# A change to a kernel

A Trainium2 kernel in raw Bass. Each change is traced through the code before it is run; then its result is given, and at the end why.

## The inputs

From the reference program:

~~~python
kernel_name = 'mk_xattn_ffn_d2_seqx_r8_34d2ea'
~~~

The reference program's inputs, by name, type and shape:

~~~text
x: float32 [4, 512, 128]
ctx_1024: float32 [4, 77, 128]
L0_xattn_w_q: float32 [128, 128]
L0_xattn_b_q: float32 [128]
L0_xattn_w_k: float32 [128, 128]
L0_xattn_b_k: float32 [128]
L0_xattn_w_v: float32 [128, 128]
L0_xattn_b_v: float32 [128]
L0_xattn_w_o: float32 [128, 128]
L0_xattn_b_o: float32 [128]
L0_ffn_w_gate: float32 [512, 128]
L0_ffn_w_up: float32 [512, 128]
L0_ffn_w_down: float32 [128, 512]
L1_xattn_Wq: float32 [128, 128]
L1_xattn_bq: float32 [128]
L1_xattn_Wk: float32 [128, 128]
L1_xattn_bk: float32 [128]
L1_xattn_Wv: float32 [128, 128]
L1_xattn_bv: float32 [128]
L1_xattn_Wo: float32 [128, 128]
L1_xattn_bo: float32 [128]
L1_ffn_W_fc: float32 [512, 128]
L1_ffn_b_fc: float32 [512]
L1_ffn_A_fc: float32 [16, 128]
L1_ffn_B_fc: float32 [512, 16]
L1_ffn_W_proj: float32 [128, 512]
L1_ffn_b_proj: float32 [128]
L1_ffn_A_proj: float32 [16, 512]
L1_ffn_B_proj: float32 [128, 16]
~~~

## The kernel

This version passes the check below. Parts that the changes do not touch are left out, as marked.

~~~python
from contextlib import ExitStack
import concourse.bass as bass
from concourse import mybir
F32 = mybir.dt.float32
BF16 = mybir.dt.bfloat16
ALU = mybir.AluOpType
ACT = mybir.ActivationFunctionType
X = mybir.AxisListType.X
RMAX = bass.bass_isa.ReduceOp.max
RADD = bass.bass_isa.ReduceOp.add
B, S, D = 4, 512, 128
CTX = 77
H = 16
DH = D // H
FF = 512
FC = FF // D
RANK = 16
P = 128
TILES = B * S // P
TPB = S // P
HC = 4
NCH = H // HC
SC = HC * CTX
HJ = H * CTX
VW = DH + 1
WC = -(-HJ // P)
WH = 3
TURN = 4
NT = -(-WC // TURN)
# ... lines 30 to 35 left out
ROUND = 12582912.0
TAKEN = -float(2 ** 120)
ISQ = float(DH) ** -0.5
# ... lines 39 to 51 left out
    for name, width in parts:
# ... lines 53 to 55 left out
PA_W = _lay(PA, ("ident", P), ("hmask", H), ("bq0", 1), ("bk0", 1), ("bv0", 1), ("vmask", WC * WH), ("wq0", D), ("wk0", D), ("wv0", D), ("wo0", D),
            ("ctx", B * CTX))
PB_W = _lay(PB, ("gate", FF), ("up", FF), ("down", FF))
PC_W = _lay(PC, ("wq1", D), ("wk1", D), ("wv1", D), ("wo1", D), ("bq1", 1), ("bk1", 1), ("bv1", 1), ("bfc", FC), ("fc", FF),
# ... lines 60 to 69 stand in the diff
    return 0 <= c + AT[stage] < TILES
class Step:
    def __init__(self, c, j=None):
        self.c, self.j = c, j
    def has(self, stage):
        return has(stage, self.c)
    def plus(self, fixed, per_pair):
        return fixed if self.j is None or per_pair == 0 else self.j * per_pair + fixed
    def done(self, tile, per_tile=1, more=0):
        return self.plus(per_tile * tile + more, 2 * per_tile)
    def loaded(self, tile):
        return self.plus(16 * (tile // 2 + 1), 16)
    def pairs(self, g, per_pair=1, more=0):
        return self.plus(per_pair * g + more, per_pair)
    def batch(self, tile):
        if self.j is None:
            return tile // TPB
# ... lines 87 to 93 stand in the diff
        self.fixed = {"setup0": setup0, "setup1": setup1}
        self.names = names
    def users(self, key):
# ... lines 97 to 99 left out
    def turn(self, step, name, back=0):
# ... lines 101 to 103 left out
        before = sum(len(self.users(k)) for k in ORDER[:ORDER.index(key)])
# ... lines 105 to 109 left out
    def take(self, pe, step, name):
        n, per_pair = self.turn(step, name)
        n -= len(self.tensors) - 1
        if n > 0:
            pe.wait_ge(self.out, step.plus(n, per_pair))
        return self.slot(step, name)
# ... lines 116 to 119 left out
    def landed(self, eng, step, name, back=0):
        n, per_pair = self.turn(step, name, back)
        eng.wait_ge(self.out, step.plus(n + 1, per_pair))
    def used(self, eng, step, name, back=0):
        n, per_pair = self.turn(step, name, back)
        eng.wait_ge(self.full, step.plus(n + 1, per_pair))
def build(nc, x, pa, pb, pc, rows, r16, out):
    with ExitStack() as ctx:
        def sb(name, shape, dt=F32):
            return ctx.enter_context(nc.sbuf_tensor(name, shape, dt))
        def sem(name):
            return ctx.enter_context(nc.semaphore(name))
        pa_s, pb_s, pc_s = sb("pa_s", [P, PA_W]), sb("pb_s", [P, PB_W]), sb("pc_s", [P, PC_W])
        row_s, r16_s = sb("row_s", [1, ROW_W]), sb("r16_s", [RANK, R16_W])
        def part(name):
            for tensor, table in ((pa_s, PA), (pb_s, PB), (pc_s, PC), (row_s, ROW), (r16_s, R16)):
                if name in table:
                    return tensor[:, table[name][0]:table[name][1]]
        ident = part("ident")
# ... lines 139 to 146 left out
        gateQ, upQ, downQ = (sb(n, [P, FF], BF16) for n in ("gateQ", "upQ", "downQ"))
        fcW, projW = sb("fcW", [P, FF]), sb("projW", [P, FF])
        KT = [sb(f"KT{l}", [P, B * CTX]) for l in range(2)]
        KB = [sb(f"KB{l}", [P, B * HJ]) for l in range(2)]
# ... lines 151 to 164 stand in the diff
        osb = {k: sb(f"osb_{k}", [P, H * VW]) for k in "ec"}
        rden = {k: sb(f"rden_{k}", [P, 2, H]) for k in "ec"}
        on = {k: sb(f"on_{k}", [P, D]) for k in "ec"}
        oT = {k: sb(f"oT_{k}", [P, P]) for k in "ec"}
        x1, x2, x2keep, x3 = (sb(n, [P, 2, D]) for n in ("x1", "x2", "x2keep", "x3"))
        amax = sb("amax", [P, 2, 4])
        actA = sb("actA", [P, 2])
        yq, yqT = sb("yq", [P, P]), sb("yqT", [P, P], BF16)
        cub = sb("cub", [P, 3])
        relu_g, up_s, prod, hid = (sb(n, [P, FF]) for n in ("relu_g", "up_s", "prod", "hid"))
        hmax = sb("hmax", [P, 2, 4])
        hA, osc = sb("hA", [P, 2]), sb("osc", [P, 2])
        hq, hqT = sb("hq", [P, FF]), sb("hqT", [P, FF], BF16)
        s1 = [sb(f"s1_{i}", [P, HJ]) for i in range(2)]
# ... lines 179 to 185 left out
        pa_in, pb_in, pc_in, row_in, r16_in = (sem(n) for n in ("pa_in", "pb_in", "pc_in", "row_in", "r16_in"))
        consts_set, kb_ready, ctx3_ready = sem("consts_set"), sem("kb_ready"), sem("ctx3_ready")
        w_summed, w_totalled, w_chain, w_ready = (sem(n) for n in ("w_summed", "w_totalled", "w_chain", "w_ready"))
        x_in, x2_kept = [sem("x_in_even"), sem("x_in_odd")], [sem("x2_kept_even"), sem("x2_kept_odd")]
        y_stored = sem("y_stored")
# ... lines 191 to 197 stand in the diff
        actA_ready, yq_ready, cub_chain, cub_ready = (sem(n) for n in ("actA_ready", "yq_ready", "cub_chain", "cub_ready"))
        prod_ready, hid_ready, hA_ready, hq_ready = (sem(n) for n in ("prod_ready", "hid_ready", "hA_ready", "hq_ready"))
        top_ready, sm1_ready, e1_ready, mask_ready, p1_ready = (
            sem(n) for n in ("top_ready", "sm1_ready", "e1_ready", "mask_ready", "p1_ready"))
        banks = [ctx.enter_context(nc.psum_tensor(f"bank{i}", [P, 512], F32)) for i in range(8)]
# ... lines 203 to 215 stand in the diff
        def values_of(layer):
# ... lines 217 to 223 stand in the diff
                    step_(Step(c, j))
            for c in range(LOOP[0] + 2 * LOOPS, LAST + 1):
                step_(Step(c))
# ... lines 227 to 229 left out
        def _(dve):
# ... lines 231 to 238 left out
                def out(self, ins):
                    self.n += 1
                    ins.then_inc(self.sem, 1)
                    return self.n
                def wait(self, n):
                    dve.wait_ge(self.sem, n)
            def ln_stats(own, step, k, src, tile):
                par = tile % 2
                if tile >= 2:
                    dve.wait_ge(ln[k]["normed"], step.done(tile - 1))
                n = own.out(dve.bn_stats(stats[k][:, par, :], src))
                own.wait(n)
                dve.bn_aggr(mv[k][:, par, :], stats[k][:, par, :]).then_inc(ln[k]["stats"], 1)
            def a_stats(own, step):
# ... lines 253 to 269 stand in the diff
                par = f % 2
                a_ = amax[:, par, :]
                dve.wait_ge(ln["f"]["centred"], step.done(f + 1))
                n = own.out(dve.tensor_reduce(a_[:, 0:1], cen["f"][:, par, :], X, ALU.max, apply_absolute_value=True))
                dve.wait_ge(ln["f"]["normed"], step.done(f + 1))
# ... lines 275 to 283 left out
            def d_hidden_scale(own, step):
# ... lines 285 to 296 left out
                osc_made = own.out(dve.tensor_tensor(osc[:, par:par + 1], h_[:, 2:3], wscale[:, 2:3], ALU.mult))
# ... lines 298 to 300 left out
            def d_residual(own, step, osc_made):
                d = step.c + AT["D"]
                par = d % 2
# ... lines 304 to 314 stand in the diff
                ln_stats(own, step, "n", x3[:, n % 2, :], n)
            def top_rounds(own, step):
                par = step.c % 2
# ... lines 318 to 335 left out
            def step_(step):
                c = step.c
                own = Own(step)
                if c >= FIRST + 2:
# ... lines 340 to 346 stand in the diff
                        dve.sem_inc(gate, 1)
                        dve.wait_ge(sm1_ready, step.done(c - 1))
# ... lines 349 to 356 stand in the diff
                    "C": {"c_recip": lambda: recip(step, "c")},
                    "N": {"n_stats": lambda: n_stats(own, step)},
                }
# ... lines 360 to 402 left out
            def round_weights(chain):
# ... lines 404 to 414 left out
                for i, (name, where, user) in enumerate((("fc", g, "lora_fc"), ("proj", u, "lora_proj"))):
# ... lines 416 to 425 left out
                    dve.scalar_tensor_tensor((fcW, projW)[i][:, :], product[:, :], LORA_SCALE, tmp, ALU.mult, ALU.add)\
                       .then_inc(where.out, 1)
            dve.wait_ge(pa_in, 16)
            s.landed(dve, setup0, "keys0")
# ... lines 430 to 436 stand in the diff
            block_keys(1, 0)
            mask_values(1, setup1)
            middle_and_end(dve, step_)
        @block.gpsimd
        def _(pool):
            def norm(step, k, src, tile, turn=None, back=1):
                par = tile % 2
                pool.wait_ge(ln[k]["stats"], step.done(tile + 1))
                if k == "f" and tile >= 2:
                    pool.wait_ge(yq_ready, step.done(tile - 1))
                pool.tensor_tensor(cen[k][:, par, :], src, mv[k][:, par, 0:1].to_broadcast([P, D]), ALU.subtract)\
                    .then_inc(ln[k]["centred"], 1)
                pool.tensor_tensor(ve[k][:, :], mv[k][:, par, 1:2], eps[:, :], ALU.add).then_inc(ln[k]["chain"], 1)
                if turn is None:
                    pool.wait_ge(ln[k]["chain"], step.done(tile + 1))
                    pool.tensor_tensor(rstd[k][:, par:par + 1], ve[k][:, :], mhalf[:, :], ALU.pow)\
                        .then_inc(ln[k]["normed"], 1)
                    return
                pool.wait_ge(ln[k]["chain"], step.done(tile, 2, 1))
                pool.tensor_tensor(rstd[k][:, par:par + 1], ve[k][:, :], mhalf[:, :], ALU.pow)\
# ... lines 457 to 463 stand in the diff
            def heads_out(step, k, tile):
                pool.wait_ge(rden_ready[k], step.done(tile + 1))
                if tile >= 1:
                    m.used(pool, step, f"{k}_oT", back=1)
                pool.tensor_tensor(heads(on[k][:, :], DH), heads(osb[k][:, :], VW)[:, :, 0:DH],
# ... lines 469 to 477 stand in the diff
                        pool.wait_ge(e1_ready, step.done(p))
                    pool.tensor_tensor(heads(sm1[:, :]), heads(s1[p % 2][:, :]),
                                       top[:, p % 2, :, 0, 0:1].to_broadcast([P, H, CTX]), ALU.subtract)\
                        .then_inc(sm1_ready, 1)
                if step.has("A"):
                    norm(step, "a", xin[:, a % 2, :], a, "a_xT")
                if step.has("C"):
                    pool.wait_ge(e1_ready, step.done(p + 1))
                    pool.wait_ge(mask_ready, step.done(p + 1))
# ... lines 487 to 492 stand in the diff
                        pool.wait_ge(w_chain, 5)
                    if f >= 1:
                        pool.wait_ge(hA_ready, step.done(f))
# ... lines 496 to 501 left out
                    u.landed(pool, step, "f_u")
                    pool.tensor_tensor(prod[:, :], relu_g[:, :], up_s[:, :], ALU.mult).then_inc(prod_ready, 1)
                    if f >= 1:
# ... lines 505 to 525 stand in the diff
                                   part("hmask").unsqueeze(2).to_broadcast([P, H, CTX]), ALU.mult).then_inc(kb_ready, 1)
# ... lines 527 to 533 stand in the diff
            s.landed(pool, setup1, "keys1")
            for b in range(1, B):
                block_keys(0, b)
# ... lines 537 to 539 left out
        def _(act):
            def keys_values(layer, setup, bias):
                keys = s.see(act, setup, f"keys{layer}")
                act.activation(KT[layer][:, :], keys[:, 0:B * CTX], ACT.Identity, bias=bias).then_inc(s.out, 1)
                act.activation(values_of(layer)[:, :, :, DH], part("vmask").unsqueeze(1).to_broadcast([P, B, WC * WH]),
# ... lines 545 to 554 stand in the diff
                def heads_out(k, tile):
                    if tile >= 1:
                        act.wait_ge(on_ready[k], step.done(tile))
                        act.sem_inc(gate, 1)
                    out(o, f"{k}_o", osb[k][:, :], width=H * VW)
                if step.has("C"):
                    act.wait_ge(top_ready, step.done(p + 1, H))
                    if p >= 1:
                        act.wait_ge(p1_ready, step.done(p))
# ... lines 564 to 588 stand in the diff
                        for k in range(2 * i, 2 * i + 2):
                            ins = act.activation(hT[:, k, :], product[:, k % 2 * 2 * P:(k % 2 + 1) * 2 * P], ACT.Gelu,
                                                 bias=part("bfc")[:, k:k + 1])
                        ins.then_inc(where.out, 1)
# ... lines 593 to 609 stand in the diff
                        act.wait_ge(y_stored, step.pairs(gg, 16))
                        act.sem_inc(gate, 1)
# ... lines 612 to 657 stand in the diff
        def _(pe):
            def keys_values(layer, setup):
                keys = s.take(pe, setup, f"keys{layer}")
# ... lines 661 to 673 left out
            def transpose(step, name, src):
                dst = m.take(pe, step, name)
                pe.transpose(dst[:, 0:P], src, ident).then_inc(m.full, 1)
            def project(step, name, k, w):
# ... lines 678 to 689 stand in the diff
                    ins = pe.transpose(dst[:, n % TURN * P:(n % TURN + 1) * P], src[:, start(n):start(n) + P], ident)
                ins.then_inc(t.full, 1)
            def weigh(step, k, layer, tile, i):
                b = step.batch(tile)
                dst = o.take(pe, step, f"{k}_o") if i == 0 else o.slot(step, f"{k}_o")
                t.landed(pe, step, f"{k}_t{i}")
                for n in range(i * TURN, min((i + 1) * TURN, WC)):
                    heads_ = (first_head(n), first_head(n) + WH) if n else (0, H)
                    ins = pe.matmul(dst[:, heads_[0] * VW:heads_[1] * VW], pT[k][:, n * P:(n + 1) * P],
                                    V[layer][:, bass.ds(b * VB_W + place(n) * WH * VW, (heads_[1] - heads_[0]) * VW)],
                                    start=(n == 0), stop=(n == WC - 1))
                if i == NT - 1:
                    ins.then_inc(o.full, 1)
            def residual(step, name, k, w, bias, x):
                dst = m.take(pe, step, name)[:, 0:D]
                m.landed(pe, step, f"{k}_oT")
                pe.matmul(dst, oT[k][:, :], part(w), start=True, stop=False)
# ... lines 707 to 727 stand in the diff
                        dst = where.take(pe, step, name)
                        for k in range(2 * i, 2 * i + 2):
# ... lines 730 to 761 stand in the diff
                                      start=(k == 0), stop=False)
# ... lines 763 to 814 stand in the diff
            pe.matmul(g.take(pe, setup1, "lora_fc")[:, :], part("afc"), part("bfcT"), start=True, stop=True)\
              .then_inc(g.full, 1)
            dst = u.take(pe, setup1, "lora_proj")
            for k in range(FC):
                ins = pe.matmul(dst[:, k * D:(k + 1) * D], part("aproj")[:, k * P:(k + 1) * P], part("bprojT"),
                                start=True, stop=True)
            ins.then_inc(u.full, 1)
            middle_and_end(pe, step_)
        @block.sync
        def _(sp):
            x_t = x.rearrange("(t p) d -> t p d", p=P)
# ... lines 826 to 842 stand in the diff
                    sp.wait_ge(dve_step[(c - 1) % 2], dve_counts[standing_for(c - 1)])
# ... lines 844 to 853 stand in the diff
            sp.dma_start(pb_s[:, :], pb).then_inc(pb_in, 16)
            sp.dma_start(pc_s[:, :], pc).then_inc(pc_in, 16)
            sp.dma_start(r16_s[:, :], r16).then_inc(r16_in, 16)
# ... lines 857 to 864 stand in the diff
    from concourse.bass_utils import run_bass_kernel_spmd
    w = {k: np.asarray(v) for k, v in w.items()}
# ... lines 867 to 872 left out
    ident = np.eye(P, dtype=dt)
# ... lines 874 to 899 left out
~~~

## The check

Each version is built for the chip and then run in the instruction-level simulator with its race detector on. The run must end, and the outputs must be finite and agree with the reference within bounds. A version can fail by a data race, a semaphore race, a deadlock, NaN or inf, wrong values, a read of memory that it has not written, or a refusal by the build. The simulator fills memory that was never written with NaN and refuses most reads of bytes that still belong to an earlier tile.

## Change 1, to the kernel above

~~~diff
--- before.py
+++ after.py
@@ -60,10 +60,10 @@
             ("proj", FF))
 ROW_W = _lay(ROW, ("bo0", D), ("bo1", D), ("bproj", D))
 R16_W = _lay(R16, ("afc", D), ("bfcT", FF), ("aproj", FF), ("bprojT", D))
-AT = {"A": 3, "E": 2, "F": 1, "D": 1, "T": 0, "C": -1, "N": -1}
+AT = {"L": 4, "A": 3, "E": 2, "F": 2, "D": 2, "Q": 1, "T": 0, "C": -1, "N": -1}
 FIRST, LAST = -AT["A"], TILES + 1
 LOOP = (4, 5)
-LOOPS = (TILES - AT["A"] - LOOP[0]) // 2
+LOOPS = (TILES - AT["L"] - LOOP[0]) // 2
 def has(stage, c):
     if stage == "G":
         return c % 2 == 1 and 3 <= c <= LAST
@@ -87,7 +87,7 @@
         return (self.j + tile // 2) // (TPB // 2)
 def standing_for(c):
     return LOOP[c % 2] if LOOP[0] <= c < LOOP[0] + 2 * LOOPS else c
-ORDER = ["setup0", FIRST, FIRST + 1, "setup1"] + list(range(FIRST + 2, LAST + 1))
+ORDER = ["setup0", FIRST, "setup1"] + list(range(FIRST + 1, LAST + 1))
 class Bank:
     def __init__(self, tensors, full, out, setup0, setup1, names):
         self.tensors, self.full, self.out = tensors, full, out
@@ -151,14 +151,14 @@
         ctx3 = sb("ctx3", [P, B * REP])
         V = [sb(f"V{l}", [P, B * VB_W]) for l in range(2)]
         xin = sb("xin", [P, 2, D])
-        stats = {k: sb(f"stats_{k}", [P, 2, 6]) for k in "afdn"}
-        mv = {k: sb(f"mv_{k}", [P, 2, 2]) for k in "afdn"}
-        ve = {k: sb(f"ve_{k}", [P, 1]) for k in "afdn"}
-        rstd = {k: sb(f"rstd_{k}", [P, 2]) for k in "afdn"}
-        cen = {k: sb(f"cen_{k}", [P, 2, D]) for k in "afdn"}
-        xn = {k: sb(f"xn_{k}", [P, D]) for k in "adn"}
-        xT = {k: sb(f"xT_{k}", [P, P]) for k in "ad"}
-        qT = {k: sb(f"qT_{k}", [P, P]) for k in "ad"}
+        stats = {k: sb(f"stats_{k}", [P, 2, 6]) for k in "afqn"}
+        mv = {k: sb(f"mv_{k}", [P, 2, 2]) for k in "afqn"}
+        ve = {k: sb(f"ve_{k}", [P, 1]) for k in "afqn"}
+        rstd = {k: sb(f"rstd_{k}", [P, 2]) for k in "afqn"}
+        cen = {k: sb(f"cen_{k}", [P, 2, D]) for k in "afqn"}
+        xn = {k: sb(f"xn_{k}", [P, D]) for k in "aqn"}
+        xT = {k: sb(f"xT_{k}", [P, P]) for k in "aq"}
+        qT = {k: sb(f"qT_{k}", [P, P]) for k in "aq"}
         s0, e0 = sb("s0", [P, HJ]), sb("e0", [P, HJ])
         nmax = sb("nmax", [P, 2, H])
         pT = {k: sb(f"pT_{k}", [P, WC * P]) for k in "ec"}
@@ -191,7 +191,7 @@
         gate = sem("gate")
         dve_step = [sem("dve_step_even"), sem("dve_step_odd")]
         dve_over, dve_cleared = sem("dve_over"), sem("dve_cleared")
-        ln = {k: {n: sem(f"{k}_{n}") for n in ("stats", "chain", "centred", "normed")} for k in "afdn"}
+        ln = {k: {n: sem(f"{k}_{n}") for n in ("stats", "chain", "centred", "normed")} for k in "afqn"}
         nmax_ready, s0_shifted, e0_ready = sem("nmax_ready"), sem("s0_shifted"), sem("e0_ready")
         rden_ready = {k: sem(f"rden_ready_{k}") for k in "ec"}
         on_ready = {k: sem(f"on_ready_{k}") for k in "ec"}
@@ -203,13 +203,13 @@
         def bank(name, tensors, setup0, setup1, names):
             return Bank(tensors, sem(f"{name}_full"), sem(f"{name}_out"), setup0, setup1, names)
         m = bank("m", [banks[0]], [], [],
-                 ["f_yT", "c_oT", "c_out", "d_xT", "d_q", "n_xT", "e_oT", "a_xT", "e_out", "a_q"])
-        o = bank("o", [banks[1]], [], [], ["c_o", "e_o"])
-        g = bank("g", [banks[2]], [], ["lora_fc"], ["f_g", "g_h0", "d_hT"])
-        u = bank("u", [banks[3]], [], ["lora_proj"], ["f_u", "g_h1", "d_down", "g_out"])
-        s = bank("s", banks[4:6], ["keys0"], ["keys1"], [f"{k}_s{i}" for k in "ed" for i in range(NCH)])
+                 ["a_xT", "e_oT", "a_q", "e_out", "q_xT", "f_yT", "q_q", "c_oT", "c_out", "n_xT"])
+        o = bank("o", [banks[1]], [], [], ["e_o", "c_o"])
+        g = bank("g", [banks[2]], [], ["lora_fc"], ["g_h0", "f_g", "d_hT"])
+        u = bank("u", [banks[3]], [], ["lora_proj"], ["g_h1", "g_out", "f_u", "d_down"])
+        s = bank("s", banks[4:6], ["keys0"], ["keys1"], [f"{k}_s{i}" for k in "aq" for i in range(NCH)])
         t = bank("t", banks[6:8], ["v0_0", "v0_1"], ["v1_0", "v1_1"],
-                 [f"{k}_t{i}" for k in "ce" for i in range(NT)])
+                 [f"{k}_t{i}" for k in "ec" for i in range(NT)])
         setup0, setup1 = Step("setup0"), Step("setup1")
         def heads(ap, w=CTX):
             return ap.rearrange("p (h j) -> p h j", j=w)
@@ -217,7 +217,7 @@
             return V[layer][:, :].rearrange("p (b w) -> p b w", b=B)[:, :, 0:WC * WH * VW]\
                 .rearrange("p b (k v) -> p b k v", v=VW)
         def middle_and_end(eng, step_):
-            for c in range(FIRST + 2, LOOP[0]):
+            for c in range(FIRST + 1, LOOP[0]):
                 step_(Step(c))
             with eng.Fori(0, LOOPS) as j:
                 for c in LOOP:
@@ -253,17 +253,17 @@
                 a = step.c + AT["A"]
                 dve.wait_ge(x_in[a % 2], step.loaded(a))
                 ln_stats(own, step, "a", xin[:, a % 2, :], a)
-            def e_max(own, step):
-                e = step.c + AT["E"]
-                s.landed(dve, step, f"e_s{NCH - 1}")
-                dve.tensor_reduce(nmax[:, e % 2, :], heads(s0[:, :]), X, ALU.max, negate=True).then_inc(nmax_ready, 1)
+            def a_max(own, step):
+                a = step.c + AT["A"]
+                s.landed(dve, step, f"a_s{NCH - 1}")
+                dve.tensor_reduce(nmax[:, a % 2, :], heads(s0[:, :]), X, ALU.max, negate=True).then_inc(nmax_ready, 1)
             def recip(step, k):
                 tile = step.c + AT[k.upper()]
                 o.landed(dve, step, f"{k}_o")
                 dve.reciprocal(rden[k][:, tile % 2, :], heads(osb[k][:, :], VW)[:, :, DH]).then_inc(rden_ready[k], 1)
             def f_stats(own, step):
                 f = step.c + AT["F"]
-                m.landed(dve, step, "e_out", back=1)
+                m.landed(dve, step, "e_out")
                 ln_stats(own, step, "f", x1[:, f % 2, :], f)
             def f_scale(own, step):
                 f = step.c + AT["F"]
@@ -304,11 +304,12 @@
                 product = u.see(dve, step, "d_down")
                 if d >= 2:
                     dve.wait_ge(x2_kept[par], step.loaded(d - 2))
+                    dve.wait_ge(ln["q"]["centred"], step.done(d - 1))
                 own.wait(osc_made)
                 dve.scalar_tensor_tensor(x2[:, par, :], product[:, 0:D], osc[:, par:par + 1], x1[:, par, :],
                                          ALU.mult, ALU.add).then_inc(u.out, 1)
                 u.landed(dve, step, "d_down")
-                ln_stats(own, step, "d", x2[:, par, :], d)
+                ln_stats(own, step, "q", x2[:, par, :], d)
             def n_stats(own, step):
                 n = step.c + AT["N"]
                 m.landed(dve, step, "c_out")
@@ -340,7 +341,7 @@
                     dve.wait_ge(dve_cleared, step.plus(c - FIRST - 1, 2))
                     dve.sem_inc(gate, 1)
                 if step.has("T"):
-                    s.landed(dve, step, f"d_s{NCH - 1}", back=1)
+                    s.landed(dve, step, f"q_s{NCH - 1}", back=1)
                     dve.sem_inc(gate, 1)
                     if c >= 2:
                         dve.wait_ge(mask_ready, step.done(c - 1))
@@ -349,8 +350,8 @@
                         dve.sem_inc(gate, 1)
                 small, kept = [], {}
                 parts = {
-                    "A": {"a_stats": lambda: a_stats(own, step)},
-                    "E": {"e_max": lambda: e_max(own, step), "e_recip": lambda: recip(step, "e")},
+                    "A": {"a_stats": lambda: a_stats(own, step), "a_max": lambda: a_max(own, step)},
+                    "E": {"e_recip": lambda: recip(step, "e")},
                     "F": {"f_stats": lambda: f_stats(own, step), "f_scale": lambda: f_scale(own, step)},
                     "D": {"d_hidden": lambda: kept.update(osc=d_hidden_scale(own, step)),
                           "d_residual": lambda: d_residual(own, step, kept["osc"])},
@@ -430,7 +431,6 @@
             block_keys(0, 0)
             mask_values(0, setup0)
             step_(Step(FIRST))
-            step_(Step(FIRST + 1))
             chain = weight_scales()
             round_weights(chain)
             s.landed(dve, setup1, "keys1")
@@ -457,7 +457,7 @@
                     .then_inc(ln[k]["chain"], 1)
                 pool.wait_ge(ln[k]["centred"], step.done(tile + 1))
                 if tile >= 1:
-                    m.used(pool, step, turn, back=1)
+                    m.used(pool, step, turn, back=back)
                 pool.wait_ge(ln[k]["chain"], step.done(tile, 2, 2))
                 pool.tensor_tensor(xn[k][:, :], cen[k][:, par, :], rstd[k][:, par:par + 1].to_broadcast([P, D]),
                                    ALU.mult).then_inc(ln[k]["normed"], 1)
@@ -469,9 +469,7 @@
                                    rden[k][:, tile % 2, :].unsqueeze(2).to_broadcast([P, H, DH]), ALU.mult)\
                     .then_inc(on_ready[k], 1)
             def step_(step):
-                a, e, f, d, p, n = (step.c + AT[k] for k in "AEFDCN")
-                if step.has("F"):
-                    norm(step, "f", x1[:, f % 2, :], f)
+                a, e, f, q, p, n = (step.c + AT[k] for k in "AEFQCN")
                 if step.has("C"):
                     pool.wait_ge(top_ready, step.done(p + 1, H))
                     if p >= 1:
@@ -487,6 +485,14 @@
                     if p >= 1:
                         t.used(pool, step, f"c_t{NT - 1}", back=1)
                     pool.tensor_tensor(p1[:, :], e1[:, :], mask[:, :], ALU.mult).then_inc(p1_ready, 1)
+                if step.has("E"):
+                    heads_out(step, "e", e)
+                if step.has("Q"):
+                    norm(step, "q", x2[:, q % 2, :], q, "q_xT")
+                if step.has("F"):
+                    norm(step, "f", x1[:, f % 2, :], f)
+                if step.has("C"):
+                    heads_out(step, "c", p)
                 if step.has("F"):
                     pool.wait_ge(actA_ready, step.done(f + 1))
                     if f == 0:
@@ -505,21 +511,15 @@
                         pool.wait_ge(hq_ready, step.done(f))
                     pool.wait_ge(prod_ready, step.done(f + 1))
                     pool.tensor_tensor(hid[:, :], prod[:, :], relu_g[:, :], ALU.mult).then_inc(hid_ready, 1)
-                if step.has("E"):
-                    pool.wait_ge(nmax_ready, step.done(e + 1))
-                    if e >= 1:
-                        t.used(pool, step, f"e_t{NT - 1}", back=1)
-                    pool.tensor_tensor(heads(e0[:, :]), heads(s0[:, :]),
-                                       nmax[:, e % 2, :].unsqueeze(2).to_broadcast([P, H, CTX]), ALU.add)\
-                        .then_inc(s0_shifted, 1)
-                if step.has("C"):
-                    heads_out(step, "c", p)
-                if step.has("D"):
-                    norm(step, "d", x2[:, d % 2, :], d, "d_xT")
                 if step.has("N"):
                     norm(step, "n", x3[:, n % 2, :], n, "n_xT")
-                if step.has("E"):
-                    heads_out(step, "e", e)
+                if step.has("A"):
+                    pool.wait_ge(nmax_ready, step.done(a + 1))
+                    if a >= 1:
+                        t.used(pool, step, f"e_t{NT - 1}")
+                    pool.tensor_tensor(heads(e0[:, :]), heads(s0[:, :]),
+                                       nmax[:, a % 2, :].unsqueeze(2).to_broadcast([P, H, CTX]), ALU.add)\
+                        .then_inc(s0_shifted, 1)
             def block_keys(layer, b):
                 pool.tensor_tensor(heads(KB[layer][:, b * HJ:(b + 1) * HJ]),
                                    KT[layer][:, b * CTX:(b + 1) * CTX].unsqueeze(1).to_broadcast([P, H, CTX]),
@@ -527,7 +527,6 @@
             pool.wait_ge(consts_set, 5)
             pool.wait_ge(pa_in, 16)
             step_(Step(FIRST))
-            step_(Step(FIRST + 1))
             pool.wait_ge(w_summed, 5)
             pool.partition_all_reduce(wtot[:, 0:3], wsum[:, 0:3], P, RADD).then_inc(w_totalled, 1)
             pool.partition_all_reduce(wtot[:, 3:5], wsum[:, 3:5], P, RMAX).then_inc(w_totalled, 1)
@@ -545,10 +544,12 @@
                                ACT.Copy).then_inc(ctx3_ready, 1)
             def step_(step):
                 c = step.c
-                a, e, f, d, p, n = (c + AT[k] for k in "AEFDCN")
+                a, e, f, d, q, p, n = (c + AT[k] for k in "AEFDQCN")
                 def out(where, name, dst, fn=ACT.Copy, width=P, **kw):
                     product = where.see(act, step, name)
                     act.activation(dst, product[0:dst.shape[0], 0:width], fn, **kw).then_inc(where.out, 1)
+                def scores_out(k, i, dst):
+                    out(s, f"{k}_s{i}", dst[:, i * SC:(i + 1) * SC], width=SC, scale=ISQ)
                 def weights_out(k, i):
                     end = min((i + 1) * TURN, WC)
                     out(t, f"{k}_t{i}", pT[k][:, i * TURN * P:end * P], width=(end - i * TURN) * P)
@@ -564,25 +565,24 @@
                     act.activation(mask[:, :], rest[p % 2][:, :], ACT.Relu, bias=-0.5, scale=1.0 / TAKEN)\
                        .then_inc(mask_ready, 1)
                 if step.has("E"):
-                    if e >= 1:
-                        act.wait_ge(s0_shifted, step.done(e))
-                        act.sem_inc(gate, 1)
-                    for i in range(NCH):
-                        out(s, f"e_s{i}", s0[:, i * SC:(i + 1) * SC], width=SC, scale=ISQ)
-                if step.has("F"):
-                    act.wait_ge(actA_ready, step.done(f + 1))
-                    act.activation(yq[:, :], cen["f"][:, f % 2, :], ACT.Copy, scale=actA[:, f % 2:f % 2 + 1], bias=ROUND)\
-                       .then_inc(yq_ready, 1)
-                    out(m, "f_yT", yqT[:, :], ACT.Copy, bias=-ROUND)
+                    for i in range(NT):
+                        weights_out("e", i)
                 if step.has("C"):
                     act.wait_ge(sm1_ready, step.done(p + 1))
                     act.activation(e1[:, :], sm1[:, :], ACT.Exp).then_inc(e1_ready, 1)
-                if step.has("F"):
-                    if f >= 1:
-                        act.wait_ge(hid_ready, step.done(f))
+                if step.has("E"):
+                    heads_out("e", e)
+                if step.has("A"):
+                    out(m, "a_xT", xT["a"][:, :])
+                if step.has("E"):
+                    out(m, "e_oT", oT["e"][:, :], ACT.Identity, bias=part("bv0"))
+                if step.has("A"):
+                    out(m, "a_q", qT["a"][:, :], ACT.Identity, bias=part("bq0"))
+                if step.has("E"):
+                    if e >= 2:
+                        u.landed(act, step, "d_down", back=2)
                         act.sem_inc(gate, 1)
-                    out(g, "f_g", relu_g[:, :], ACT.Relu, width=FF)
-                    out(u, "f_u", up_s[:, :], width=FF)
+                    out(m, "e_out", x1[:, e % 2, :])
                 if step.has("G"):
                     for i, (where, name) in enumerate(((g, "g_h0"), (u, "g_h1"))):
                         product = where.see(act, step, name)
@@ -593,17 +593,9 @@
                 if step.has("C"):
                     for i in range(NT):
                         weights_out("c", i)
-                if step.has("D"):
-                    act.wait_ge(hA_ready, step.done(d + 1))
-                    act.activation(hq[:, :], hid[:, :], ACT.Copy, scale=hA[:, d % 2:d % 2 + 1], bias=ROUND)\
-                       .then_inc(hq_ready, 1)
-                if step.has("D"):
-                    out(g, "d_hT", hqT[:, :], ACT.Copy, width=FF, bias=-ROUND)
-                if step.has("C"):
                     heads_out("c", p)
-                if step.has("E"):
-                    act.wait_ge(s0_shifted, step.done(e + 1))
-                    act.activation(e0[:, :], e0[:, :], ACT.Exp).then_inc(e0_ready, 1)
+                if step.has("Q"):
+                    out(m, "q_xT", xT["q"][:, :])
                 if step.has("G"):
                     gg = (c - 3) // 2
                     if gg >= 1:
@@ -612,46 +604,56 @@
                     product = u.see(act, step, "g_out")
                     act.activation(y[:, :, :], product[:, 0:2 * D].rearrange("p (i d) -> p i d", i=2), ACT.Copy)\
                        .then_inc(u.out, 1)
-                if step.has("E"):
-                    weights_out("e", 0)
-                    weights_out("e", 1)
+                if step.has("F"):
+                    act.wait_ge(actA_ready, step.done(f + 1))
+                    act.activation(yq[:, :], cen["f"][:, f % 2, :], ACT.Copy, scale=actA[:, f % 2:f % 2 + 1], bias=ROUND)\
+                       .then_inc(yq_ready, 1)
+                    out(m, "f_yT", yqT[:, :], ACT.Copy, bias=-ROUND)
+                if step.has("A"):
+                    if a >= 1:
+                        act.wait_ge(s0_shifted, step.done(a))
+                        act.sem_inc(gate, 1)
+                    scores_out("a", 0, s0)
+                if step.has("Q"):
+                    out(m, "q_q", qT["q"][:, :], ACT.Identity, bias=part("bq1"))
+                if step.has("A"):
+                    scores_out("a", 1, s0)
                 if step.has("C"):
                     out(m, "c_oT", oT["c"][:, :], ACT.Identity, bias=part("bv1"))
-                if step.has("E"):
-                    weights_out("e", 2)
+                if step.has("A"):
+                    scores_out("a", 2, s0)
                 if step.has("C"):
                     out(m, "c_out", x3[:, p % 2, :])
-                if step.has("D"):
-                    out(m, "d_xT", xT["d"][:, :])
-                    out(m, "d_q", qT["d"][:, :], ACT.Identity, bias=part("bq1"))
-                if step.has("E"):
-                    heads_out("e", e)
-                if step.has("D"):
-                    if d >= 2:
-                        act.wait_ge(sm1_ready, step.done(d - 1))
+                if step.has("A"):
+                    scores_out("a", 3, s0)
+                if step.has("F"):
+                    if f >= 1:
+                        act.wait_ge(hid_ready, step.done(f))
+                        act.sem_inc(gate, 1)
+                    out(g, "f_g", relu_g[:, :], ACT.Relu, width=FF)
+                    out(u, "f_u", up_s[:, :], width=FF)
+                if step.has("Q"):
+                    if q >= 2:
+                        act.wait_ge(sm1_ready, step.done(q - 1))
                         act.sem_inc(gate, 1)
                     for i in range(NCH):
-                        out(s, f"d_s{i}", s1[d % 2][:, i * SC:(i + 1) * SC], width=SC, scale=ISQ)
+                        scores_out("q", i, s1[q % 2])
                 if step.has("N"):
                     out(m, "n_xT", x4T[:, n % 2, :])
-                if step.has("E"):
-                    out(m, "e_oT", oT["e"][:, :], ACT.Identity, bias=part("bv0"))
-                if step.has("A"):
-                    out(m, "a_xT", xT["a"][:, :])
-                if step.has("E"):
-                    if e >= 2:
-                        u.landed(act, step, "d_down", back=1)
-                        act.sem_inc(gate, 1)
-                    out(m, "e_out", x1[:, e % 2, :])
-                if step.has("A"):
-                    out(m, "a_q", qT["a"][:, :], ACT.Identity, bias=part("bq0"))
+                if step.has("D"):
+                    act.wait_ge(hA_ready, step.done(d + 1))
+                    act.activation(hq[:, :], hid[:, :], ACT.Copy, scale=hA[:, d % 2:d % 2 + 1], bias=ROUND)\
+                       .then_inc(hq_ready, 1)
+                    out(g, "d_hT", hqT[:, :], ACT.Copy, width=FF, bias=-ROUND)
+                if step.has("A"):
+                    act.wait_ge(s0_shifted, step.done(a + 1))
+                    act.activation(e0[:, :], e0[:, :], ACT.Exp).then_inc(e0_ready, 1)
             act.wait_ge(pa_in, 16)
             act.activation(ctx3[:, :].rearrange("p (b r j) -> p b r j", r=3, j=CTX),
                            part("ctx").rearrange("p (b j) -> p b j", j=CTX).unsqueeze(2).to_broadcast([P, B, 3, CTX]),
                            ACT.Copy).then_inc(ctx3_ready, 1)
             keys_values(0, setup0, part("bk0"))
             step_(Step(FIRST))
-            step_(Step(FIRST + 1))
             keys_values(1, setup1, part("bk1"))
             middle_and_end(act, step_)
         @block.tensor
@@ -678,12 +680,10 @@
                 dst = m.take(pe, step, name)
                 m.landed(pe, step, f"{name[0]}_xT")
                 pe.matmul(dst[:, 0:P], part(w), xT[k][:, :], start=True, stop=True).then_inc(m.full, 1)
-            def scores(step, name, k, layer, tile):
-                b = step.batch(tile)
-                for i in range(NCH):
-                    dst = s.take(pe, step, f"{name}_s{i}")
-                    keys = KB[layer][:, bass.ds(b * HJ + i * SC, SC)]
-                    pe.matmul(dst[:, 0:SC], qT[k][:, :], keys, start=True, stop=True).then_inc(s.full, 1)
+            def scores(step, k, layer, tile, i):
+                dst = s.take(pe, step, f"{k}_s{i}")
+                keys = KB[layer][:, bass.ds(step.batch(tile) * HJ + i * SC, SC)]
+                pe.matmul(dst[:, 0:SC], qT[k][:, :], keys, start=True, stop=True).then_inc(s.full, 1)
             def turn_weights(step, k, i, src):
                 dst = t.take(pe, step, f"{k}_t{i}")
                 for n in range(i * TURN, min((i + 1) * TURN, WC)):
@@ -707,21 +707,15 @@
                 pe.matmul(dst, ones[:, :], part(bias), start=False, stop=False)
                 pe.matmul(dst, ident, x, start=False, stop=True).then_inc(m.full, 1)
             def step_(step):
-                a, e, f, d, p, n = (step.c + AT[k] for k in "AEFDCN")
+                a, e, f, d, q, p, n = (step.c + AT[k] for k in "AEFDQCN")
                 if step.has("E"):
-                    if e == 0:
-                        pe.wait_ge(kb_ready, 1)
-                    m.landed(pe, step, "a_q", back=1)
-                    scores(step, "e", "a", 0, e)
-                if step.has("F"):
-                    pe.wait_ge(yq_ready, step.done(f + 1))
-                    transpose(step, "f_yT", yq[:, :])
-                    m.landed(pe, step, "f_yT")
-                    if f == 0:
-                        pe.wait_ge(w_ready, 3)
-                    for where, name, w in ((g, "f_g", gateQ), (u, "f_u", upQ)):
-                        dst = where.take(pe, step, name)
-                        pe.matmul(dst[:, :], yqT[:, :], w[:, :], start=True, stop=True).then_inc(where.full, 1)
+                    pe.wait_ge(e0_ready, step.done(e + 1))
+                    turn_weights(step, "e", 0, e0)
+                    turn_weights(step, "e", 1, e0)
+                    weigh(step, "e", 0, e, 0)
+                    turn_weights(step, "e", 2, e0)
+                    weigh(step, "e", 0, e, 1)
+                    weigh(step, "e", 0, e, 2)
                 if step.has("G"):
                     m.landed(pe, step, "n_xT", back=1)
                     for i, (where, name) in enumerate(((g, "g_h0"), (u, "g_h1"))):
@@ -730,32 +724,30 @@
                             ins = pe.matmul(dst[:, k % 2 * 2 * P:(k % 2 + 1) * 2 * P], fcW[:, k * P:(k + 1) * P],
                                             x4T[:, :, :].rearrange("p i t -> p (i t)"), start=True, stop=True)
                         ins.then_inc(where.full, 1)
+                if step.has("A"):
+                    pe.wait_ge(ln["a"]["normed"], step.done(a + 1))
+                    transpose(step, "a_xT", xn["a"][:, :])
+                if step.has("E"):
+                    pe.wait_ge(on_ready["e"], step.done(e + 1))
+                    transpose(step, "e_oT", on["e"][:, :])
+                if step.has("A"):
+                    project(step, "a_q", "a", "wq0")
+                if step.has("E"):
+                    residual(step, "e_out", "e", "wo0", "bo0", xin[:, e % 2, :])
                 if step.has("C"):
                     pe.wait_ge(p1_ready, step.done(p + 1))
                     turn_weights(step, "c", 0, p1)
                     turn_weights(step, "c", 1, p1)
                     weigh(step, "c", 1, p, 0)
                     turn_weights(step, "c", 2, p1)
-                if step.has("D"):
-                    pe.wait_ge(hq_ready, step.done(d + 1))
-                    dst = g.take(pe, step, "d_hT")
-                    for k in range(FC):
-                        ins = pe.transpose(dst[:, k * P:(k + 1) * P], hq[:, k * P:(k + 1) * P], ident)
-                    ins.then_inc(g.full, 1)
-                if step.has("C"):
                     weigh(step, "c", 1, p, 1)
                     weigh(step, "c", 1, p, 2)
-                if step.has("D"):
-                    dst = u.take(pe, step, "d_down")
-                    g.landed(pe, step, "d_hT")
-                    for k in range(FC):
-                        ins = pe.matmul(dst[:, 0:D], hqT[:, k * P:(k + 1) * P], downQ[:, k * D:(k + 1) * D],
-                                        start=(k == 0), stop=(k == FC - 1))
-                    ins.then_inc(u.full, 1)
+                if step.has("Q"):
+                    pe.wait_ge(ln["q"]["normed"], step.done(q + 1))
+                    transpose(step, "q_xT", xn["q"][:, :])
                 if step.has("G"):
                     g.landed(pe, step, "g_h0")
                     dst = u.take(pe, step, "g_out")
-                    u.landed(pe, step, "g_h1")
                     for i in range(2):
                         for k in range(FC):
                             pe.matmul(dst[:, i * D:(i + 1) * D], hT[:, k, i * P:(i + 1) * P], projW[:, k * D:(k + 1) * D],
@@ -763,52 +755,61 @@
                         pe.matmul(dst[:, i * D:(i + 1) * D], ones[:, :], part("bproj"), start=False, stop=False)
                         ins = pe.matmul(dst[:, i * D:(i + 1) * D], ident, x3[:, i, :], start=False, stop=True)
                     ins.then_inc(u.full, 1)
-                if step.has("E"):
-                    pe.wait_ge(e0_ready, step.done(e + 1))
-                    turn_weights(step, "e", 0, e0)
-                    turn_weights(step, "e", 1, e0)
+                if step.has("F"):
+                    pe.wait_ge(yq_ready, step.done(f + 1))
+                    transpose(step, "f_yT", yq[:, :])
+                if step.has("A"):
+                    if a == 0:
+                        pe.wait_ge(kb_ready, 1)
+                    m.landed(pe, step, "a_q")
+                    scores(step, "a", 0, a, 0)
+                if step.has("Q"):
+                    project(step, "q_q", "q", "wq1")
+                if step.has("A"):
+                    scores(step, "a", 0, a, 1)
                 if step.has("C"):
                     pe.wait_ge(on_ready["c"], step.done(p + 1))
                     transpose(step, "c_oT", on["c"][:, :])
-                if step.has("E"):
-                    weigh(step, "e", 0, e, 0)
-                    turn_weights(step, "e", 2, e0)
+                if step.has("A"):
+                    scores(step, "a", 0, a, 2)
                 if step.has("C"):
                     pe.wait_ge(x2_kept[p % 2], step.loaded(p))
                     residual(step, "c_out", "c", "wo1", "bo1", x2keep[:, p % 2, :])
-                if step.has("E"):
-                    weigh(step, "e", 0, e, 1)
-                if step.has("D"):
-                    pe.wait_ge(ln["d"]["normed"], step.done(d + 1))
-                    transpose(step, "d_xT", xn["d"][:, :])
-                if step.has("E"):
-                    weigh(step, "e", 0, e, 2)
-                if step.has("D"):
-                    project(step, "d_q", "d", "wq1")
-                if step.has("D"):
-                    if d == 0:
+                if step.has("A"):
+                    scores(step, "a", 0, a, 3)
+                if step.has("F"):
+                    m.landed(pe, step, "f_yT")
+                    if f == 0:
+                        pe.wait_ge(w_ready, 3)
+                    for where, name, w in ((g, "f_g", gateQ), (u, "f_u", upQ)):
+                        dst = where.take(pe, step, name)
+                        pe.matmul(dst[:, :], yqT[:, :], w[:, :], start=True, stop=True).then_inc(where.full, 1)
+                if step.has("Q"):
+                    if q == 0:
                         pe.wait_ge(kb_ready, 2 * B)
-                    m.landed(pe, step, "d_q")
-                    scores(step, "d", "d", 1, d)
+                    m.landed(pe, step, "q_q")
+                    for i in range(NCH):
+                        scores(step, "q", 1, q, i)
                 if step.has("N"):
                     pe.wait_ge(ln["n"]["normed"], step.done(n + 1))
                     transpose(step, "n_xT", xn["n"][:, :])
-                if step.has("E"):
-                    pe.wait_ge(on_ready["e"], step.done(e + 1))
-                    transpose(step, "e_oT", on["e"][:, :])
-                if step.has("A"):
-                    pe.wait_ge(ln["a"]["normed"], step.done(a + 1))
-                    transpose(step, "a_xT", xn["a"][:, :])
-                if step.has("E"):
-                    residual(step, "e_out", "e", "wo0", "bo0", xin[:, e % 2, :])
-                if step.has("A"):
-                    project(step, "a_q", "a", "wq0")
+                if step.has("D"):
+                    pe.wait_ge(hq_ready, step.done(d + 1))
+                    dst = g.take(pe, step, "d_hT")
+                    for k in range(FC):
+                        ins = pe.transpose(dst[:, k * P:(k + 1) * P], hq[:, k * P:(k + 1) * P], ident)
+                    ins.then_inc(g.full, 1)
+                    dst = u.take(pe, step, "d_down")
+                    g.landed(pe, step, "d_hT")
+                    for k in range(FC):
+                        ins = pe.matmul(dst[:, 0:D], hqT[:, k * P:(k + 1) * P], downQ[:, k * D:(k + 1) * D],
+                                        start=(k == 0), stop=(k == FC - 1))
+                    ins.then_inc(u.full, 1)
             pe.wait_ge(pa_in, 16)
             pe.wait_ge(row_in, 16)
             pe.wait_ge(consts_set, 1)
             keys_values(0, setup0)
             step_(Step(FIRST))
-            step_(Step(FIRST + 1))
             pe.wait_ge(pc_in, 16)
             keys_values(1, setup1)
             pe.wait_ge(r16_in, 16)
@@ -826,17 +827,6 @@
             out_g = out.rearrange("(g i p) d -> g p i d", i=2, p=P)
             def step_(step):
                 c = step.c
-                a = c + AT["A"]
-                if step.has("A"):
-                    if a >= 2:
-                        m.used(sp, step, "e_out", back=1)
-                    sp.dma_start(xin[:, a % 2, :], x_t[step.plus(a, 2)]).then_inc(x_in[a % 2], 16)
-                if step.has("T"):
-                    u.landed(sp, step, "d_down", back=1)
-                    if c >= 2:
-                        sp.sem_inc(gate, 1)
-                        m.used(sp, step, "c_out", back=1)
-                    sp.dma_start(x2keep[:, c % 2, :], x2[:, c % 2, :]).then_inc(x2_kept[c % 2], 16)
                 if c >= FIRST + 1:
                     sp.wait_ge(dve_over, step.plus(c - FIRST, 2))
                     sp.sem_inc(gate, 1)
@@ -844,10 +834,22 @@
                     sp.sem_inc(gate, 1)
                     sp.sem_clear(dve_step[(c - 1) % 2])
                     sp.sem_inc(dve_cleared, 1)
+                if step.has("T"):
+                    u.landed(sp, step, "d_down", back=2)
+                    if c >= 2:
+                        sp.sem_inc(gate, 1)
+                        m.used(sp, step, "c_out", back=1)
+                    sp.dma_start(x2keep[:, c % 2, :], x2[:, c % 2, :]).then_inc(x2_kept[c % 2], 16)
+                if step.has("L"):
+                    tile = c + AT["L"]
+                    if tile >= 2:
+                        m.used(sp, step, "e_out")
+                    sp.dma_start(xin[:, tile % 2, :], x_t[step.plus(tile, 2)]).then_inc(x_in[tile % 2], 16)
                 if step.has("G"):
                     gg = (c - 3) // 2
                     u.landed(sp, step, "g_out")
                     sp.dma_start(out_g[step.pairs(gg, 1)], y[:, :, :]).then_inc(y_stored, 16)
+            sp.dma_start(xin[:, 0, :], x_t[0]).then_inc(x_in[0], 16)
             sp.dma_start(pa_s[:, :], pa).then_inc(pa_in, 16)
             sp.dma_start(row_s[:, :], rows).then_inc(row_in, 16)
             step_(Step(FIRST))
@@ -857,8 +859,8 @@
             step_(Step(FIRST + 1))
             middle_and_end(sp, step_)
             sp.wait_ge(y_stored, 16 * (TILES // 2))
-DUE = {"f_stats": 1, "f_scale": 9, "a_stats": 16, "e_max": 26, "d_hidden": 58, "d_residual": 74, "c_recip": 78,
-       "n_stats": 90, "e_recip": 110}
+DUE = {"a_stats": 4, "e_recip": 28, "f_stats": 40, "f_scale": 50, "c_recip": 56, "n_stats": 72, "a_max": 78,
+       "d_hidden": 94, "d_residual": 110}
 def kernel(x, ctx_1024, **w):
     import numpy as np
     import concourse.bacc as bacc
~~~

### Trace

1. Hunks in order.
- AT, LOOPS: stage offsets become L 4, A 3, E/F/D 2, Q 1, T 0, C/N -1; the loop count uses L.
- ORDER: one step, not two, lies between setup0 and setup1.
- Buffers: the second-layer norm set `d` is renamed `q` (stats, mv, ve, rstd, cen, xn, xT, qT).
- Bank names of m, o, g, u and t are re-ordered, and those of s are renamed.
- `middle_and_end` starts at FIRST + 1.
- DVE: `e_max` becomes `a_max`; f_stats loses back=1; `d_residual` gains a wait on `ln["q"]["centred"]`; the second explicit step call goes.
- Pool, ACT and PE: stages are re-ordered; the second explicit step call goes from each; PE loses `u.landed(pe, step, "g_h1")`.
- SP: the clear block moves first, the x load becomes stage L, tile 0 of xin is loaded before the steps. DUE is new.

2. Stage ranges. TILES = 16, FIRST = -3, LAST = 17. A runs at c = -3..12, L at -4..11, E/F/D at -2..13, Q at -1..14, T at 0..15, C/N at 1..16. L's c = -4 does not exist; `sp.dma_start(xin[:, 0, :], x_t[0])` covers tile 0. LOOPS = (16-4-4)//2 = 4, so the loop covers c = 4..11, and c = 11 loads tile 15. In the loop every stage is active. These bounds are consistent.

3. Do the name lists match the order of PE's takes?
- m on PE: a_xT, e_oT, a_q, e_out, q_xT, f_yT, q_q, c_oT, c_out, n_xT, the same as the list.
- o: e_o, c_o. g: g_h0, f_g, d_hT. u: g_h1, g_out, f_u, d_down. t: e then c. s: a_s0..3, then q_s0..3.
- ACT drains m in the same sequence, and s too.

All agree.

4. Does the removed g_h1 wait leave hT half written? u has one tensor, so `take` for g_out waits on `self.out` until every earlier turn, g_h1 among them, has been drained by ACT. The wait was redundant.

5. New overwrites. e0 is written by Pool for tile a after `t.used(pool, step, f"e_t{NT - 1}")` of the same step, which is tile a-1's last transpose. x2[par] is rewritten after x2_kept of tile d-2 and after q's centred count d-1, which covers tile d-2. x1 is rewritten after `u.landed(act, step, "d_down", back=2)`, which is tile e-2. These lines order the accesses.

6. Who runs which step, once each? `middle_and_end` now begins with `range(FIRST + 1, LOOP[0])`, that is c = -2..3. DVE, Pool, ACT and PE each had `step_(Step(FIRST + 1))` deleted, so each runs -3, setup1, then -2, -1 and on. On SP the last hunk shows `step_(Step(FIRST + 1))` followed by `middle_and_end(sp, step_)` as context lines, not deleted. SP therefore runs -3, -2, -2, -1, and so on.

7. What does the repeated SP step do? At c = -2 the block `if c >= FIRST + 1` is active: wait dve_over >= 1, wait `dve_step[(c - 1) % 2]` >= `dve_counts[standing_for(c - 1)]`, clear it, increment dve_cleared. (c-1)%2 = (-3)%2 = 1, so the odd semaphore is concerned. L is active too: tile 2, wait e_out used, DMA into xin[:, 0, :], x_in[0] += 16.

8. First pass. DVE step -3 has only A. `a_stats` makes one `own.out` in printed code (bn_stats); `a_max` increments nmax_ready. The count is therefore 1 as far as the printed lines show; how dve_counts is filled is left out. SP sees 1, clears odd to 0, and dve_cleared becomes 1. After PE's e_out of tile 0 it loads tile 2, and x_in[0] goes from 16 to 32.

9. Second pass. dve_over >= 1 is already met. The odd semaphore is 0, so SP waits for something to raise it to 1 again. The next user of the odd semaphore is DVE step -1. Its gate `dve.wait_ge(dve_cleared, step.plus(c - FIRST - 1, 2))` needs 1, which holds. DUE places a_stats first: x_in[0] >= 32 holds, bn_stats of tile 2 raises odd to 1, and DVE then issues `own.wait(n)` with n = 1.

10. The same increment that frees DVE's wait frees SP's, which was meant for step -3. SP goes on to `sp.sem_clear(dve_step[(c - 1) % 2])` in the middle of DVE's step -1. Does anything order that clear after DVE's own wait? dve_over >= 1 speaks only of step -3, and no other wait stands between. So the clear is unordered with DVE's wait for 1 and with the later increments of that step, such as those of the hidden-scale chain. On the architecture page of the Trainium skill, engines run in parallel and synchronize only through semaphores, so nothing else supplies the order.

11. Consequences after that. If the clear wins over DVE's wait, DVE waits for a 1 that never returns; if it loses, later counts in that step are short by at least one, so a later own wait starves. The duplicate DMA rewrites xin[:, 0, :] while Pool's centring of tile 2 may be reading it: only bn_stats is ordered before that DMA. x_in[0] also stands 16 too high, so the wait of 48 for tile 4 can be met by the duplicate.

12. Ranking. Up to c = -2 the printed code is orderly. The repeated SP step is certain in the program, and the stray clear of the odd dve_step comes before the duplicate DMA and before any starvation. The expected failure is a semaphore race there; hang and the xin data race come behind it as alternatives.

Verdict before the run: it fails with a semaphore race (chance of passing: 3 in 100).

### Result

The version failed with a semaphore race.

~~~text
SemaphoreRace: Activation (I-3941) increments semaphore 169:t_out from 4 to 5 and is not ordered after PE (I-5056)'s wait for it >= 4, which can be met by DVE (I-124) (incremented it to 4) and also by this update: on hardware the wait may pass after either.
~~~

## Trying a fix

The message: PE's wait for `t_out` >= 4 can be met by DVE's fourth increment or by Activation's drain of `e_t0`. `ORDER` now puts setup1 before step -2, so `v1_0`, `v1_1` are turns 2, 3 and `e_t0`, `e_t1` turns 4, 5. With two banks, `e_t0` waits for 3 and `e_t1` for 4. DVE likely drains `v1_1` in `mask_values(1, setup1)`. Moving `a_max` into step -3 makes `e0` ready before that drain, so Activation's increment can stand in for it. PE must see setup1 drained before step -2, after its lora matmuls, which `round_weights` needs. The other banks are single, or Activation alone drains them. Steps 6 to 11 also name a real fault, SP's repeated step -2; it goes too.

~~~diff
--- before.py
+++ after.py
@@ -821,4 +821,5 @@
                                 start=True, stop=True)
             ins.then_inc(u.full, 1)
+            t.landed(pe, setup1, "v1_1")
             middle_and_end(pe, step_)
         @block.sync
@@ -857,5 +858,4 @@
             sp.dma_start(pc_s[:, :], pc).then_inc(pc_in, 16)
             sp.dma_start(r16_s[:, :], r16).then_inc(r16_in, 16)
-            step_(Step(FIRST + 1))
             middle_and_end(sp, step_)
             sp.wait_ge(y_stored, 16 * (TILES // 2))
~~~

The new wait for 4 precedes every transpose of step -2, so Activation's increment to 5 comes after it and after DVE's increments. From PE, DVE needs for that drain only products that PE has already issued, so no cycle should arise. SP then clears each `dve_step` once and loads tile 2 once. The remaining risk is a fault hidden behind these two, in the `back=2` counts, whose code is left out, or in the reordered stages. Chance of passing: 73 in 100.

The patched version passed the check.

The run confirms both edits together, on the simulator and not on a chip; neither was tested alone. The added wait and the deleted SP call cure the faults as read from the code, and the stage reorder stays. PE gives up starting step -2 before `v1_1` is drained. That DVE drains it in `mask_values(1, setup1)` remains a guess at left-out lines.

## Why change 1 failed

The rule that decides the case is the message's: "on hardware the wait may pass after either". A wait for a count does not tell whose increment reached it when increments of two engines that nothing orders can each bring it there.

In the kernel before the change, the first `t` turns after setup1 belonged to step -1, and their `e_max` followed `mask_values` on DVE. That chain protected the wait.

A chip could be harmed too: `e_t1` could overwrite `v1_1`'s bank while DVE still has to read it (not run; the slot choice is left out). The Trainium skill's architecture page gives engines no order but semaphores.

The rule for the second fault: each engine must run each step exactly once, because the counts are computed from the step number.

The trace in hindsight. The forecast of a semaphore race was right, but by another cause: steps 6 to 10 decided it on SP's repeated `step_(Step(FIRST + 1))` and dve_step, while the message names t_out.

Step 12 is false: "Up to c = -2 the printed code is orderly". At c = -2 the wait in the take of `e_t1` can be met by ACT's drain of `e_t0`. Step 3 compared name order alone and never counted `t` across setup1. Step 2's "every stage is active" is false for G, which needs `c % 2 == 1`. Step 4's "drained by ACT" holds for `g_h1` but not for every earlier turn of `u`: DVE drains `d_down` in `d_residual`; its conclusion stands.

The second fault, SP's repeated step, stands in the printed lines; the patched version deletes that call. No run settles its consequences, since none tested it alone. Steps 8 and 9 rest on left-out lines for dve_counts, `Own` and how DUE is used.

To carry over. When a change moves pipeline steps to the other side of a setup phase, recount each bank's first waits after the setup, and check that no later drain by another engine can supply the count meant for the setup's last drain. Check also that each engine still runs each moved step once.
